# A change to a kernel

A Trainium2 kernel in raw Bass. Each change is traced through the code before it is run; then its result is given, and at the end why.

## The inputs

From the reference program:

~~~python
kernel_name = 'mk_decoder_preln_d1_seqx_r8_5a46d4'
~~~

The reference program's inputs, by name, type and shape:

~~~text
x: float32 [32, 128, 128]
ctx_1024: float32 [32, 128, 128]
L0_attn_W_attn: float32 [384, 128]
L0_attn_b_attn: float32 [384]
L0_attn_W_proj: float32 [128, 128]
L0_attn_b_proj: float32 [128]
L0_xattn_Wk: float32 [128, 128]
L0_xattn_Wv: float32 [128, 128]
L0_xattn_bv: float32 [128]
L0_xattn_Wq: float32 [128, 128]
L0_xattn_bq: float32 [128]
L0_xattn_Wo: float32 [128, 128]
L0_xattn_bo: float32 [128]
L0_ffn_router_w: float32 [8, 128]
L0_ffn_w_gate: float32 [8, 128, 256]
L0_ffn_w_up: float32 [8, 128, 256]
L0_ffn_w_down: float32 [8, 256, 128]
L0_ffn_sw_gate: float32 [128, 256]
L0_ffn_sw_up: float32 [128, 256]
L0_ffn_sw_down: float32 [256, 128]
L0_ffn_gate_w: float32 [1, 128]
~~~

## The kernel

This version passes the check below. Parts that the changes do not touch are left out, as marked.

~~~python
from contextlib import ExitStack
import concourse.bass as bass
from concourse import mybir
fp32 = mybir.dt.float32
fp32r = mybir.dt.float32r
bf16 = mybir.dt.bfloat16
u32 = mybir.dt.uint32
ALU = mybir.AluOpType
ACT = mybir.ActivationFunctionType
AX = mybir.AxisListType
B = 32
T = 128
C = 128
NH = 16
HD = C // NH
GB = 4
NG = B // GB
HJ = 4
NJ = NH // HJ
HR = 3 * HD
KR = HJ * HR
VW = 32
E = 8
FF = 256
NE = E + 1
FT = FF // 128
# ... lines 27 to 30 left out
REG = B * T + T
TILES = 2 * B + E - 1
SPARE = E - 1
XROWS = E * REG + SPARE * T
TRASH = 2 * B * T
RW = 132
RK = 33
AHEAD = 4
XL = 8
ORDER = [
# ... lines 41 to 48 left out
    ("router", -7, None, None),
# ... lines 50 to 65 left out
    ("scatter", -11, None, 1),
    ("scatter", -10, None, 3),
    ("rstd_ffn", -6, None, None),
    ("attn_out", -3, None, None),
    ("turn_xprobs", -5, None, None),
    ("values", -2, None, None),
# ... lines 72 to 78 left out
    ("norm_xattn", -3, None, None),
    ("scores", 0, 2, None),
    ("scores", 0, 3, None),
    ("project", 2, 0, 0),
    ("xproject", -4, None, None),
    ("scores_t", -1, 0, None),
    ("project", 2, 4, 0),
    ("project", 2, 2, 0),
    ("project", 2, 7, 0),
    ("xout", -5, None, None),
    ("scores_t", -1, 1, None),
# ... lines 90 to 107 stand in the diff
ROUTE_CONSTS = 4 + 2 * E + 4
CONSTS = 8
STORES = 3
W_LOADS = 16
BANK = {"turn_xprobs": 1, "turn_x": 2, "turn_y": 1, "xproject": 2, "attn_out": 2, "values": 0,
        "xscores": 2, "turn_ffn": 1, "xout": 3, "turn_max": 3, "project_v": 3, "tall_sums": 0,
        "router": 1, "turn_x2": 0, "ranks": 0, "project": (0, 1, 1, 3, 3, 3, 2, 2)}
SETUP_FILLS = (1, 1, 1, 1)
def bank_fills():
    count, fill = list(SETUP_FILLS), {}
    for item in [x for s in range(FIRST_SLOT, END_SLOT) for x in timeline(s)]:
# ... lines 119 to 126 left out
def build(nc, x, ctx_in, W_attn, b_attn, W_proj, b_proj, Wk, Wv, bv, Wq, bq, Wo, bo, router_w,
          w_gate, w_up, w_down, sw_gate, sw_up, sw_down, gate_w, rope, lo_sign, out):
    ctx = ExitStack()
    with ctx:
        def sb(name, shape, dt=fp32):
            return ctx.enter_context(nc.sbuf_tensor(name, shape, dt))
        def sem(name):
            return ctx.enter_context(nc.semaphore(name))
        res = sb("res", [T, B, C])
        x3T = sb("x3T", [C, B * T])
        t_qk = sb("t_qk", [128, 2 * NJ, GB * T])
        qk_stack = sb("qk_stack", [128, 4, 2 * NJ, T], fp32r)
        wide = sb("wide", [128, 2 * E * 2 * FF], fp32r)
        q_slots = wide[0:KR + 1, 0:4 * NJ * HJ * T].rearrange("p (r j i t) -> p r j i t", r=4, j=NJ, i=HJ)
        wgu_hi = wide[:, 0:E * 2 * FF].rearrange("p (e f) -> p e f", e=E)
        wgu_lo = wide[:, E * 2 * FF:].rearrange("p (e f) -> p e f", e=E)
        k_slots = sb("k_slots", [KR, 2, NJ, HJ, T], fp32r)
# ... lines 144 to 146 left out
        vst = sb("vst", [T, GB, NH, VW])
# ... lines 148 to 151 left out
        yu = sb("yu", [T, NJ * T])
# ... lines 153 to 172 left out
        glog = sb("glog", [T, B])
        cwg = sb("cwg", [T, B])
# ... lines 175 to 185 left out
        wgs_hi = sb("wgs_hi", [128, 2 * FF], fp32r)
        wgs_lo = sb("wgs_lo", [128, 2 * FF], fp32r)
# ... lines 188 to 194 left out
        padpos = sb("padpos", [T, E], u32)
# ... lines 196 to 201 left out
        bqk = sb("bqk", [KR, 2 * NJ])
# ... lines 203 to 206 left out
        wqk_hi = sb("wqk_hi", [C, 2 * NJ, KR], fp32r)
        wqk_lo = sb("wqk_lo", [C, 2 * NJ, KR], fp32r)
# ... lines 209 to 216 left out
        flat = probs[:].rearrange("p r h t -> p (r h t)")
        raw = flat[:, 0:12 * C].rearrange("p (k c) -> p k c", c=C)
        wa = raw[:, 0:3, :]
        wsq = raw[:, 3:8, :]
        bcol = raw[:, 8:10, :]
        wqkT = raw[:, 10:12, :]
        brow = flat[0:1, 12 * C:12 * C + 2 * NJ * KR].rearrange("p (k r) -> p k r", r=KR)
        h_all = flat[:, 0:2 * FT * 512].rearrange("p (r f t) -> p r f t", r=2, f=FT)
        silu = flat[:, 2 * FT * 512:3 * FT * 512].rearrange("p (f t) -> p f t", f=FT)
        kcol = sb("kcol", [T, 1])
        ids = sb("ids", [T, 1], u32)
# ... lines 228 to 233 stand in the diff
        padrow = t_flat[:, XL * RW:(XL + E + SPARE) * RW].rearrange("p (n c) -> p n c", c=RW)
        padrow_i = padrow.bitcast(u32)
        xe_hi = qk_stack[:, 0, 0:4, :]
        xe_lo = qk_stack[:, 0, 4:8, :]
        yload = wide[:, 0:B * 2 * C].bitcast(fp32).rearrange("p (b r) -> p b r", b=B)
        vflat = vst[:].rearrange("p u h v -> p (u h v)")
        xsilu = vflat[:, 0:768].rearrange("p (n f) -> p n f", n=3)
        xh = vflat[:, 768:1536].rearrange("p (n f) -> p n f", n=3)
        xhT = flat[:, 3 * FT * 512:3 * FT * 512 + 768].rearrange("p (n f) -> p n f", n=3)
        ybuf = ctx_t
        cmp32 = vflat[:, 1536:1536 + E * 32].rearrange("p (e k) -> p e k", e=E)
        xs = nc.dram_tensor("xs", (XROWS, RW), fp32).ap()
        ys = nc.dram_tensor("ys", (TRASH + (E + SPARE) * T, C), fp32).ap()
# ... lines 247 to 249 left out
        x_in = [sem("x_in0"), sem("x_in1")]
        w_in = sem("w_in"); wd_in = sem("wd_in"); wgu_in = sem("wgu_in")
        ctx_loaded = [sem(f"ctx_loaded{i}") for i in range(4)]
        out_written = sem("out_written")
        filled = [sem(f"bank_filled{i}") for i in range(SHARED)]
        drained = [sem(f"bank_drained{i}") for i in range(SHARED)]
        const_ready = sem("const_ready"); pool_step = sem("pool_step"); setup_done = sem("setup_done")
        dve_step = sem("dve_step"); q_cleared = sem("q_cleared"); act_step = sem("act_step")
        x_stats = sem("x_stats"); x_rstd = sem("x_rstd"); x_centred = sem("x_centred"); x_normed = sem("x_normed")
        x_part = sem("x_part"); x_ln = sem("x_ln"); xhi_done = sem("xhi_done"); xT_split = sem("xT_split")
        xbias_added = sem("xbias_added")
        rounded = sem("rounded"); stacked = sem("stacked");
        q_slotted = [sem(f"q_slotted{i}") for i in range(4)]; k_slotted = [sem(f"k_slotted{i}") for i in range(4)]
        scored = sem("scored"); maxed = sem("maxed"); scored_t = sem("scored_t")
        max_placed = sem("max_placed"); exped = sem("exped"); probs_ready = sem("probs_ready")
        y_inverse = sem("y_inverse")
        x1_part = sem("x1_part"); x1_stats = sem("x1_stats"); x1_ln = sem("x1_ln"); x1_rstd = sem("x1_rstd")
        x1b_ready = sem("x1b_ready"); xn2_ready = sem("xn2_ready"); xneg_ready = sem("xneg_ready")
        x_inverse = sem("x_inverse")
        x2_part = sem("x2_part"); x2_stats = sem("x2_stats"); x2_ln = sem("x2_ln"); x2_rstd = sem("x2_rstd"); x2_centred = sem("x2_centred")
        xn3_ready = sem("xn3_ready");
        topped = sem("topped"); centred = sem("centred"); route_exped = sem("route_exped")
        ranked = sem("ranked"); routed = sem("routed"); scattered = [sem("scattered0"), sem("scattered1")]
        rows_copied = sem("rows_copied"); pool_const = sem("pool_const"); padded = sem("padded"); pad_in = sem("pad_in")
        tables = sem("tables"); table_ready = sem("table_ready"); pad_ready = sem("pad_ready")
        tabled = sem("tabled"); route_step = sem("route_step"); consts_cast = sem("consts_cast"); wgs_in = sem("wgs_in")
        wgs_split = sem("wgs_split"); wgu_hi_done = sem("wgu_hi_done"); wgu_split = sem("wgu_split")
        xb_split = sem("xb_split"); xb_hi_done = sem("xb_hi_done")
        gate_done = sem("gate_done"); up_done = sem("up_done"); silu_done = sem("silu_done"); h_ready = sem("h_ready")
        down_done = sem("down_done"); mixed = sem("mixed")
        xloaded = [sem(f"xloaded{i}") for i in range(XL)]
        xe_turned = sem("xe_turned"); xe_hi_done = sem("xe_hi_done"); xe_split = sem("xe_split")
# ... lines 282 to 288 stand in the diff
                self.engine = engine
            def ge(self, s, n):
                if n > 0:
                    self.engine.wait_ge(s, n)
            def bank_free(self, item):
                bank, n = FILL[item]
                if n:
                    self.engine.wait_ge(drained[bank], n)
                return PM[bank]
            def bank_filled(self, item):
# ... lines 299 to 301 left out
            def bank_read(self, item):
                if item[1] < 0:
                    return
                bank, n = FILL[item]
                self.engine.wait_ge(drained[bank], n + 1)
            def run(self, stages):
                for s in range(FIRST_SLOT, END_SLOT):
# ... lines 309 to 314 left out
        def _(sp):
# ... lines 316 to 330 left out
            sp.dma_start(res[:, GB:B, :], x[GB:B].rearrange("b t c -> t b c")).then_inc(x_in[1], 16)
# ... lines 332 to 336 left out
            for k, m in enumerate((sw_gate, sw_up)):
                sp.dma_start(wgs_raw[:, k * FF:(k + 1) * FF], m).then_inc(wgs_in, 16)
            def turn_x2(b):
                if b + 4 >= B:
                    return
                w.bank_read(("turn_x2", b))
                sp.dma_start(ctx_t[:, b % 4, :], ctx_in[b + 4])\
                    .then_inc(ctx_loaded[b % 4], 16)
            def stack_lo(b):
                w.ge(stacked, b + 1)
# ... lines 347 to 349 left out
                w.ge(scored, NJ * (b - 1))
                for i in range(HJ):
                    r = slice(HR * i, HR * (i + 1))
                    sp.dma_start(k_slots[r, b % 2, :, i, :].bitcast(fp32), qk_stack[r, b % 4, NJ:, :].bitcast(fp32)).then_inc(k_slotted[b % 4], 16)
                w.ge(scored_t, NJ * (b - 3))
                for i in range(HJ):
                    r = slice(HR * i, HR * (i + 1))
                    sp.dma_start(q_slots[r, b % 4, :, i, :].bitcast(fp32), qk_stack[r, b % 4, 0:NJ, :].bitcast(fp32)).then_inc(q_slotted[b % 4], 16)
            def turn_max(b):
                w.bank_read(("turn_max", b))
                if b < 4:
                    sp.wait_ge(q_cleared, 1)
                w.ge(scored_t, NJ * (b - 3))
# ... lines 363 to 377 stand in the diff
            sp.wait_ge(table_ready, 1)
            for i in range(TILES):
                if i >= XL:
                    sp.wait_ge(y_written[(i - XL) % 4], 16 * ((i - XL) // 4 + 1))
                row = sp.value_load(tabrow[0:1, 1, i:i + 1], min_val=0, max_val=XROWS - T)
                sp.dma_start(xload[:, i % XL, :], xs[bass.ds(row, T), :]).then_inc(xloaded[i % XL], 16)
            for k in range(4):
                sp.wait_ge(y_written[k], 16 * len(range(k, TILES, 4)))
            for g in range(NG):
                sp.dma_start(yload[:, g * GB:(g + 1) * GB, :],
                             ys[g * GB * T * 2:(g + 1) * GB * T * 2, :].rearrange("(u t k) c -> t u (k c)", u=GB, t=T))\
                    .then_inc(y_loaded[g], 16)
            for g in range(NG):
                sp.wait_ge(y_both, g + 1)
                sp.dma_start(out[g * GB:(g + 1) * GB].rearrange("b t c -> t b c"), res[:, g * GB:(g + 1) * GB, :])\
                    .then_inc(out_written, 16)
            sp.wait_ge(out_written, 16 * NG)
        @block.gpsimd
        def _(pool):
# ... lines 397 to 407 left out
            for m in (ident, ident16):
                const(pool.memset(m[:], 0.0))
                const(pool.affine_select(out=m[:], in_=m[:], compare_op=ALU.not_equal, fill=1.0, base=0,
                                         pattern=[[-1, 128]], channel_multiplier=1))
            const(pool.memset(causal[:], 0.0))
            const(pool.affine_select(out=causal[:], in_=causal[:], compare_op=ALU.is_ge, fill=MASKED, base=0,
                                     pattern=[[0, HJ], [-1, T]], channel_multiplier=1))
# ... lines 415 to 417 left out
            const(pool.memset(vst[:], 0.0))
            const(pool.memset(vst[:, :, :, HD:HD + 1], 1.0))
            assert consts[0] == CONSTS + STORES
            const(pool.memset(tri16[:], 1.0))
            const(pool.affine_select(out=tri16[:], in_=tri16[:], compare_op=ALU.is_gt, fill=0.0, base=0,
                                     pattern=[[1, 128]], channel_multiplier=-1))
# ... lines 424 to 429 left out
            const(pool.iota(rowid[:], pattern=[[1, 2], [2 * T, GB]], base=0, channel_multiplier=2))
            const(pool.iota(ids[:], pattern=[[0, 1]], base=0, channel_multiplier=1))
            pool.iota(ramps[:], pattern=[[128, 32]], base=0, channel_multiplier=0).then_inc(const_ready, 1)
            def norm_x(g):
                w.ge(x_rstd, g + 1)
                w.bank_read(("turn_x", g - 1))
                part = res[:, g * GB:(g + 1) * GB, :]
                pool.tensor_tensor(xn1[:], part, mv1[:, :, 0:1].broadcast_to([T, GB, C]), ALU.subtract).then_inc(x_centred, 1)
# ... lines 438 to 443 left out
                pool.tensor_tensor(part, part, bias1[:].rearrange("p (a c) -> p a c", a=1).broadcast_to([T, GB, C]), ALU.add)\
                    .then_inc(xbias_added, 1)
            def norm_xattn(b):
                w.ge(x1_rstd, b + 1)
                w.bank_read(("turn_x2", b - 1))
                pool.tensor_scalar(xn2[:], x1[:, b % 4, :], mv2[:, 0:1], rs2[:, 0:1], ALU.subtract, ALU.mult)\
                    .then_inc(xn2_ready, 1)
            def norm_ffn(b):
                g, u = b // GB, b % GB
                row = xrow[:, g % 2, 0, u, 0:C]
                w.ge(x2_rstd, b + 1)
                w.ge(scattered[g % 2], 16 * 2 * GB * (g // 2))
                pool.tensor_tensor(row, res[:, b, :], mv3[:, 0:1].broadcast_to([T, C]), ALU.subtract).then_inc(x2_centred, 1)
                w.ge(x2_centred, b + 1)
                pool.tensor_tensor(row, row, rs3[:, 0:1].broadcast_to([T, C]), ALU.mult).then_inc(xn3_ready, 1)
            def scatter(b):
                g, u = b // GB, b % GB
                w.ge(routed, g + 1)
                for k in range(2):
                    pool.indirect_dma_start(out=xs, out_offset=bass.IndirectOffsetOnAxis(ap=posu[:, g % 2, k, u:u + 1], axis=0),
                                            in_=xrow[:, g % 2, k, u, :], in_offset=None).then_inc(scattered[g % 2], 16)
            def scores_t(b, j):
                w.ge(exped, NJ * b + j + 1)
                part = probs[:, b % 2, j * HJ:(j + 1) * HJ, :]
                pool.affine_select(out=part, in_=part, compare_op=ALU.is_ge, fill=0.0, base=0,
                                   pattern=[[0, HJ], [1, T]], channel_multiplier=-1).then_inc(probs_ready, 1)
            def attn_out(b):
# ... lines 471 to 494 stand in the diff
            pe.wait_ge(const_ready, CONSTS)
            pe.wait_ge(w_in, 16 * W_LOADS)
            pe.wait_ge(dve_step, 1)
            for k in range(3):
                pe.transpose(PM[0][:, k * C:(k + 1) * C], wa[:, k, :], ident[:])
            pe.transpose(PM[0][:, 3 * C:4 * C], wsq[:, 0, :], ident[:]).then_inc(filled[0], 1)
            pe.transpose(PM[1][:, 0:C], wsq[:, 4, :], ident[:])
            for k in range(2 * NJ):
                pe.matmul(PM[1][0:KR, 2 * C + k:2 * C + k + 1], brow[:, k, :], one_row[:, 0:1], start=True, stop=True)
            pe.transpose(PM[1][:, C:C + NE], wr[:], ident[0:NE, 0:NE]).then_inc(filled[1], 1)
# ... lines 505 to 519 left out
            def project(g, n):
                col = (n + NJ) % (2 * NJ)
# ... lines 522 to 536 left out
            def scores(b, j):
                n = NJ * b + j
# ... lines 539 to 544 left out
            def turn_max(b):
                bank = w.bank_free(("turn_max", b))
                w.ge(maxed, NJ * (b + 1))
                pe.transpose(bank[0:NH, 0:T], negmax[:, b % 2, :], ident[:]).then_inc(put_bank(("turn_max", b)), 1)
            def scores_t(b, j):
                n = NJ * b + j
# ... lines 551 to 554 left out
                pe.matmul(PT[j % 2][:], qk_stack[0:KR + 1, b % 4, NJ + j, :], q_slots[:, b % 4, j].rearrange("p a t -> p (a t)"),
                          start=True, stop=True).then_inc(scored_t, 1)
            def values(b):
                bank = w.bank_free(("values", b))
                w.ge(probs_ready, NJ * (b + 1))
                w.bank_read(("project_v", b))
                for j in range(NJ):
                    for i in range(HJ):
                        h = j * HJ + i
                        mm = pe.matmul(bank[VW * i:VW * (i + 1), j * T:(j + 1) * T], vst[:, b % 4, h, :],
                                       probs[:, b % 2, h, :], start=True, stop=True, skip_group_check=True)
                mm.then_inc(put_bank(("values", b)), 1)
            def tall_sums(b):
                bank = w.bank_free(("tall_sums", b))
                w.bank_read(("values", b))
                for j in range(NJ):
                    mm = pe.transpose(bank[:, j * T:(j + 1) * T], yu[:, j * T:(j + 1) * T], ident[:])
                mm.then_inc(put_bank(("tall_sums", b)), 1)
            def turn_y(b):
                bank = w.bank_free(("turn_y", b))
                w.bank_read(("tall_sums", b))
                pe.transpose(bank[:, 0:T], yn[:], ident[:]).then_inc(put_bank(("turn_y", b)), 1)
            def attn_out(b):
                bank = w.bank_free(("attn_out", b))
                w.bank_read(("turn_y", b))
                pe.matmul(bank[:, 0:C], ynT[:], wpT[:], start=True, stop=True).then_inc(put_bank(("attn_out", b)), 1)
# ... lines 581 to 587 left out
            def xproject(b):
                bank = w.bank_free(("xproject", b))
                w.bank_read(("turn_x2", b))
# ... lines 591 to 593 left out
            def xscores(b):
                bank = w.bank_free(("xscores", b))
                w.bank_read(("xproject", b))
                pe.matmul(bank[:, 0:T], qa[:], xcT[:, b % 2, 1, :], start=True, stop=True)\
                    .then_inc(put_bank(("xscores", b)), 1)
            def turn_xprobs(b):
                bank = w.bank_free(("turn_xprobs", b))
                w.bank_read(("xscores", b))
                pe.transpose(bank[:, 0:T], xprobs[:], ident[:]).then_inc(put_bank(("turn_xprobs", b)), 1)
            def xout(b):
                bank = w.bank_free(("xout", b))
                w.bank_read(("turn_xprobs", b))
                pe.matmul(bank[:, 0:C], xprobsT[:], cm[:, b % 2, :], start=True, stop=True)\
                    .then_inc(put_bank(("xout", b)), 1)
# ... lines 608 to 611 left out
            def router(b):
                bank = w.bank_free(("router", b))
                w.bank_read(("turn_ffn", b))
                pe.matmul(bank[:, 0:NE], x3T[:, b * T:(b + 1) * T], wrT[:], start=True, stop=True).then_inc(put_bank(("router", b)), 1)
            def ranks(g):
                bank = w.bank_free(("ranks", g))
# ... lines 618 to 621 left out
                pe.matmul(bank[:, GB * E:GB * E + E], ones16[:], nxt, start=True, stop=True).then_inc(put_bank(("ranks", g)), 1)
            def gate_up(g):
                k = g % 2
                pe.wait_ge(xb_split, g + 1)
                if g == 0:
                    pe.wait_ge(wgs_split, 1)
                    pe.wait_ge(maxed, NJ * B)
                    pe.wait_ge(exped, NJ * B)
                if g == AHEAD:
                    pe.wait_ge(xe_h, TILES)
                    pe.wait_ge(xe_split, TILES)
                for f in range(FT):
                    w.ge(h_ready, FT * (g - 1) + f + 1)
                    for dst, col, done in ((PS[f], f * 128, gate_done), (PT[f], FF + f * 128, up_done)):
                        for r, (a, m) in enumerate(((wgs_hi, xT_hi), (wgs_hi, xT_lo), (wgs_lo, xT_hi))):
                            mm = pe.matmul(dst[:], a[:, col:col + 128], m[:, k, :], start=(r == 0), stop=(r == 2))
                        mm.then_inc(done, 1)
            def down(g):
                pe.wait_ge(h_ready, FT * (g + 1))
                if g == 0:
                    pe.wait_ge(wd_in, 16 * NE)
                    for k in range(2):
                        pe.wait_ge(drained[k], FILLS[k])
                w.ge(mixed, g - 1)
                if g == AHEAD:
                    pe.wait_ge(xe_y, TILES)
                for f in range(FT):
                    for t in range(GB):
                        mm = pe.matmul(PM[g % 2][:, t * C:(t + 1) * C], h_all[:, g % 2, f, t * T:(t + 1) * T],
# ... lines 651 to 669 stand in the diff
                if i < 2:
                    pe.wait_ge(h_ready, FT * AHEAD)
                pe.transpose(PT[i % 2][:, 0:T], xload[:, i % XL, 0:C], ident[:]).then_inc(xe_turned, 1)
            def gates(i, e):
                w.ge(xe_split, i + 1)
                w.ge(xe_h, i - 1)
                if i == 0:
                    pe.wait_ge(wgu_split, E)
                for r, (a, m) in enumerate(((xe_hi, wgu_hi), (xe_hi, wgu_lo), (xe_lo, wgu_hi))):
                    mm = pe.matmul(PS[i % 2][:], a[:, i % 4, :], m[:, bass.ds(e, 1), :].rearrange("p a f -> p (a f)"),
# ... lines 680 to 687 left out
            def downs(i, e):
                w.ge(xe_hT, i + 1)
                w.ge(xe_y, i - 1)
                if i < 2:
                    pe.wait_ge(mixed, AHEAD)
                for f in range(FT):
                    mm = pe.matmul(PM[i % 2][:, 0:C], xhT[:, i % 3, f * 128:(f + 1) * 128],
                                   wd[:, bass.ds(e, 1), f, :].rearrange("p a c -> p (a c)"), start=(f == 0), stop=(f == FT - 1))
# ... lines 696 to 698 left out
            for s in range(TILES + 3):
                if s < TILES:
                    turn(s)
                if 0 <= s - 1 < TILES:
                    expert[s - 1] = pe.value_load(tabrow[0:1, 0, s - 1:s], min_val=0, max_val=E - 1)
# ... lines 704 to 708 left out
            for g in range(AHEAD, NG):
                gate_up(g)
                if g > AHEAD:
                    down(g - 1)
            down(NG - 1)
        @block.scalar
        def _(act):
            w = Waits(act)
            act.preload_act_table_set("natural_log_exp_and_others")
            def turn_max(b):
                bank, drain = w.bank_filled(("turn_max", b))
                w.ge(max_placed, 16 * b)
                act.activation(max_rows[:], bank[0:NH, 0:T], ACT.Copy).then_inc(drain, 1)
# ... lines 722 to 728 left out
            def turn_x(g):
                bank, drain = w.bank_filled(("turn_x", g))
                act.activation(xT_hi[:, 0, :], bank[:], ACT.Copy).then_inc(xhi_done, 1)
                act.activation(xT[:], bank[:], ACT.Copy).then_inc(drain, 1)
            def stacks(b):
                u = b % GB
                w.bank_read(("project", b // GB, 7))
                w.ge(scored_t, NJ * (b - 3))
                act.activation(qk_stack[0:KR, b % 4], t_qk[0:KR, :, u * T:(u + 1) * T], ACT.Copy).then_inc(rounded, 1)
            def project_v(b):
# ... lines 739 to 741 left out
                act.activation(vst[:, b % 4, :, 0:HD], bank[:, 0:C].rearrange("p (h d) -> p h d", d=HD), ACT.Copy)\
                    .then_inc(drain, 1)
            def scores_t(b, j):
                w.ge(scored_t, NJ * b + j + 1)
                act.activation(probs[:, b % 2, j * HJ:(j + 1) * HJ, :].rearrange("p a t -> p (a t)"), PT[j % 2][:], ACT.Exp)\
                    .then_inc(exped, 1)
            def values(b):
                bank, drain = w.bank_filled(("values", b))
                w.bank_read(("tall_sums", b - 1))
                act.activation(yu[:], bank[:], ACT.Copy).then_inc(drain, 1)
            def turn_y(b):
                bank, drain = w.bank_filled(("turn_y", b))
                w.bank_read(("attn_out", b - 1))
                act.activation(ynT[:], bank[:, 0:T], ACT.Copy).then_inc(drain, 1)
# ... lines 756 to 760 left out
            def turn_x2(b):
                bank, drain = w.bank_filled(("turn_x2", b))
                act.activation(xcT[:, b % 2].rearrange("p a t -> p (a t)"), bank[:, 0:2 * T], ACT.Copy).then_inc(drain, 1)
            def xproject(b):
                bank, drain = w.bank_filled(("xproject", b))
                w.bank_read(("xout", b - 2))
                act.activation(qa[:], bank[:, 0:T], ACT.Identity, bias=bqA[:, 0:1])
                act.activation(cm[:, b % 2, :], bank[:, T:2 * T], ACT.Copy).then_inc(drain, 1)
            def xscores(b):
                bank, drain = w.bank_filled(("xscores", b))
                w.ge(xneg_ready, b + 1)
                w.bank_read(("turn_xprobs", b - 1))
                w.ge(x_inverse, b - 1)
                act.activation(xprobs[:], bank[:, 0:T], ACT.Exp, bias=xneg[:, 0:1], accum_out=xsum[:, b % 2, :]).then_inc(drain, 1)
            def turn_xprobs(b):
                bank, drain = w.bank_filled(("turn_xprobs", b))
                w.bank_read(("xout", b - 1))
                act.activation(xprobsT[:], bank[:, 0:T], ACT.Copy).then_inc(drain, 1)
# ... lines 779 to 783 left out
            def turn_ffn(b):
                bank, drain = w.bank_filled(("turn_ffn", b))
                act.activation(x3T[:, b * T:(b + 1) * T], bank[:, 0:T], ACT.Copy).then_inc(drain, 1)
            def route(g):
                act.wait_ge(centred, g + 1)
                act.activation(mx9[:], mx9[:], ACT.Exp).then_inc(route_exped, 1)
            def split(g):
                w.ge(up_done, FT * (g - 1))
                act.activation(xT_hi[:, g % 2, :], x3T[:, g * GB * T:(g + 1) * GB * T], ACT.Copy).then_inc(xb_hi_done, 1)
            def silus(g):
                for f in range(FT):
# ... lines 795 to 814 stand in the diff
                act.activation(xe_hi[:, i % 4, :], PT[i % 2][:, 0:T], ACT.Copy).then_inc(xe_hi_done, 1)
            def gated(i):
                act.wait_ge(xe_gated, i + 1)
                w.ge(xe_h, i - 2)
                act.activation(xsilu[:, i % 3, :], PS[i % 2][:, 0:FF], ACT.Silu).then_inc(xe_silu, 1)
            def keep_y(i):
                act.wait_ge(xe_downed, i + 1)
                w.ge(y_written[i % 4], 16 * (i // 4))
                act.activation(ybuf[:, i % 4, :], PM[i % 2][:, 0:C], ACT.Copy).then_inc(xe_y, 1)
            for s in range(TILES + 4):
# ... lines 825 to 830 left out
            for g in range(AHEAD, NG):
                if g + 1 < NG:
# ... lines 833 to 835 left out
        def _(dve):
# ... lines 837 to 856 left out
            dve.memset(qk_stack[KR:KR + 1, :, NJ:, :].bitcast(fp32), 1.0)
# ... lines 858 to 863 left out
            dve.tensor_copy(bqk[:], PM[1][0:KR, 2 * C:2 * C + 2 * NJ])
# ... lines 865 to 874 left out
            dve.tensor_tensor(lo, wqk, hi.bitcast(fp32), ALU.subtract)
# ... lines 876 to 889 left out
            dve.tensor_tensor(wgs_lo[:], wgs_raw, wgs_hi[:].bitcast(fp32), ALU.subtract).then_inc(wgs_split, 1)
# ... lines 891 to 893 left out
            def turn_x(g):
                w.bank_read(("turn_x", g))
                w.ge(xhi_done, g + 1)
                dve.tensor_tensor(xT_lo[:, 0, :], xT[:], xT_hi[:, 0, :].bitcast(fp32), ALU.subtract).then_inc(xT_split, 1)
            def project(g, n):
                bank, drain = w.bank_filled(("project", g, n))
                col = (n + NJ) % (2 * NJ)
                w.ge(stacked, g * GB)
                dve.scalar_tensor_tensor(out=t_qk[0:KR, col, :].rearrange("p (u t) -> p u t", u=GB),
                                         in0=bank[0:KR, :].rearrange("p (u t) -> p u t", u=GB), scalar=bqk[:, col:col + 1],
                                         in1=ropes[:, col // NJ, :].rearrange("p (a t) -> p a t", a=1).broadcast_to([KR, GB, T]),
                                         op0=ALU.add, op1=ALU.mult).then_inc(drain, 1)
            def stack_lo(b):
                u = b % GB
                w.ge(rounded, b + 1)
                for k, cs in enumerate((slice(0, NJ), slice(NJ, 2 * NJ))):
                    part = qk_stack[0:KR, b % 4, cs, :]
                    ins = dve.scalar_tensor_tensor(out=part, in0=part.bitcast(fp32), scalar=lo_rows[:, k:k + 1],
                                                   in1=t_qk[0:KR, cs, u * T:(u + 1) * T], op0=ALU.mult, op1=ALU.add)
                ins.then_inc(stacked, 1)
            def scores(b, j):
                w.ge(scored, NJ * b + j + 1)
                if j == 0:
                    w.bank_read(("turn_max", b - 2))
                dve.reduce_max(negmax[:, b % 2, j * HJ:(j + 1) * HJ], PS[j % 2][:].rearrange("p (i t) -> p i t", i=HJ),
                               axis=AX.X, negate=True).then_inc(maxed, 1)
            def tall_sums(b):
# ... lines 921 to 924 left out
                w.bank_read(("turn_y", b - 1))
# ... lines 926 to 930 left out
            def attn_out(b):
                bank, drain = w.bank_filled(("attn_out", b))
# ... lines 933 to 935 left out
                dve.tensor_tensor(x1[:, b % 4, :], bank[:, 0:C], one(b), ALU.add).then_inc(drain, 1)
                w.bank_read(("attn_out", b))
# ... lines 938 to 941 left out
            def xscores(b):
                bank, _ = w.bank_filled(("xscores", b))
                w.bank_read(("xscores", b - 1))
                dve.reduce_max(xneg[:], bank[:, 0:T], axis=AX.X, negate=True).then_inc(xneg_ready, 1)
            def turn_xprobs(b):
                w.bank_read(("xscores", b))
                dve.reciprocal(xinv[:], xsum[:, b % 2, :]).then_inc(x_inverse, 1)
            def xout(b):
                bank, drain = w.bank_filled(("xout", b))
                w.ge(x_inverse, b + 1)
                w.ge(x1b_ready, b + 1)
                dve.scalar_tensor_tensor(out=one(b), in0=bank[:, 0:C], scalar=xinv[:, 0:1], in1=x1b[:, b % 4, :],
                                         op0=ALU.mult, op1=ALU.add).then_inc(drain, 1)
                w.bank_read(("xout", b))
# ... lines 956 to 959 left out
            def router(b):
                g, u = b // GB, b % GB
                bank, drain = w.bank_filled(("router", b))
# ... lines 963 to 966 left out
            ahead = [0]
            def rstep(ins):
                ahead[0] += 1
                ins.then_inc(route_step, 1)
                dve.wait_ge(route_step, ahead[0])
            def route(g):
                p = g % 2
                w.bank_read(("router", GB * (g + 1) - 1))
                m8, i8 = mx8[:, p], ix8[:, p]
                dve.tensor_scalar(mx9[:, :, E:NE], glog[:, g * GB:(g + 1) * GB].rearrange("p (u a) -> p u a", a=1), -1.0, None, ALU.mult)
                dve.tensor_tensor(mx9[:, :, 0:E], m8, m8[:, :, 0:1].broadcast_to([T, GB, E]), ALU.subtract).then_inc(centred, 1)
# ... lines 978 to 981 left out
                rstep(dve.tensor_tensor(selb[:], sel[:, 0], sel[:, 1], ALU.add))
                for u in range(GB):
                    nxt = cum[:, p, u + 1, :] if u + 1 < GB else cum[:, 1 - p, 0, :]
                    ins = dve.tensor_tensor(nxt, cum[:, p, u, :], selb[:, u, :], ALU.add)
# ... lines 986 to 990 left out
                dve.tensor_scalar(xrow_i[:, p, :, :, C + 1], rowid[:], float(2 * T * GB * g), None, ALU.add)
                dve.wait_ge(route_exped, g + 1)
                dve.tensor_scalar(cwg[:, g * GB:(g + 1) * GB].rearrange("p (u a) -> p u a", a=1), mx9[:, :, E:NE], 1.0, None, ALU.add)
                rstep(dve.reduce_sum(rsum[:], mx9[:, :, 0:E], axis=AX.X))
# ... lines 995 to 998 left out
            def ranks(g):
                p = g % 2
                bank, drain = w.bank_filled(("ranks", g))
                if g == NG - 1:
                    dve.tensor_copy(tab[:, 0, :], bank[:, GB * E:GB * E + E])
                rstep(dve.tensor_tensor(rank[:], bank[:, 0:GB * E].rearrange("p (u e) -> p u e", u=GB),
                                        eoff[:].rearrange("p (a e) -> p a e", a=1).broadcast_to([T, GB, E]), ALU.add))
                for k in range(2):
                    ins = dve.tensor_tensor(sel[:, k], sel[:, k], rank[:], ALU.mult)
                rstep(ins)
                rstep(dve.reduce_sum(posf[:], sel[:], axis=AX.X))
                dve.wait_ge(route_step, ahead[0])
                dve.tensor_copy(posu[:, p], posf[:]).then_inc(drain, 1)
                w.bank_read(("ranks", g))
                dve.memset(rsum[:], 0.0).then_inc(routed, 1)
                if g == NG - 1:
                    table()
            def table():
# ... lines 1017 to 1023 stand in the diff
                rstep(dve.reduce_sum(cnt, cmp32, axis=AX.X))
                rstep(dve.tensor_copy(end[:, 0:1], cnt[:, 0:1]))
                for e in range(1, E):
                    rstep(dve.tensor_tensor(end[:, e:e + 1], end[:, e - 1:e], cnt[:, e:e + 1], ALU.add))
                rstep(dve.tensor_scalar(rank[:, 0, :], end, kcol[:, 0:1], None, ALU.is_le))
                rstep(dve.tensor_tensor(rank[:, 1, :], rank[:, 0, :], cnt, ALU.mult))
                dve.reduce_sum(ek[:, 0:1], rank[:, 0, :], axis=AX.X)
                rstep(dve.reduce_sum(off[:, 0:1], rank[:, 1, :], axis=AX.X))
                rstep(dve.tensor_tensor(off[:, 0:1], kcol[:], off[:, 0:1], ALU.subtract))
                rstep(dve.tensor_scalar(off[:, 0:1], off[:, 0:1], float(T), None, ALU.mult))
                rstep(dve.scalar_tensor_tensor(out=off[:, 0:1], in0=ek[:, 0:1], scalar=float(REG), in1=off[:, 0:1],
                                               op0=ALU.mult, op1=ALU.add))
                dve.tensor_scalar(ek[:, 0:1], ek[:, 0:1], float(E - 1), None, ALU.min).then_inc(tables, 1)
            def split(g):
                dve.wait_ge(xb_hi_done, g + 1)
                w.ge(up_done, FT * (g - 1))
                dve.tensor_tensor(xT_lo[:, g % 2, :], x3T[:, g * GB * T:(g + 1) * GB * T], xT_hi[:, g % 2, :].bitcast(fp32), ALU.subtract)\
                    .then_inc(xb_split, 1)
            def hidden(g):
                for f in range(FT):
                    dve.wait_ge(silu_done, FT * g + f + 1)
                    dve.wait_ge(up_done, FT * g + f + 1)
                    w.ge(down_done, g - 1)
                    dve.tensor_tensor(h_all[:, g % 2, f, :], silu[:, f, :], PT[f][:], ALU.mult).then_inc(h_ready, 1)
            def mix(g):
                dve.wait_ge(down_done, g + 1)
                for t in range(GB):
                    part = res[:, g * GB + t, :]
# ... lines 1052 to 1070 stand in the diff
            def hidden_x(i):
                dve.wait_ge(xe_silu, i + 1)
                w.ge(xe_h_turned, i - 2)
                dve.scalar_tensor_tensor(out=xh[:, i % 3, :], in0=xsilu[:, i % 3, :], scalar=xload[:, i % XL, C:C + 1],
                                         in1=PS[i % 2][:, FF:2 * FF], op0=ALU.mult, op1=ALU.mult).then_inc(xe_h, 1)
            def keep_hT(i):
                dve.wait_ge(xe_h_turned, i + 1)
                w.ge(xe_downed, i - 2)
                dve.tensor_copy(xhT[:, i % 3, :], PM[2 + i % 2][:, 0:FF]).then_inc(xe_hT, 1)
            for s in range(TILES + 3):
                if s < TILES:
                    rest(s)
                if 0 <= s - 2 < TILES:
                    keep_hT(s - 2)
# ... lines 1085 to 1104 stand in the diff
         'L0_ffn_w_gate', 'L0_ffn_w_up', 'L0_ffn_w_down', 'L0_ffn_sw_gate', 'L0_ffn_sw_up', 'L0_ffn_sw_down',
         'L0_ffn_gate_w']
def lo_signs():
    import numpy as np
    term = np.arange(KR) // HD % 3
    return -np.stack([term == 2, term == 1], axis=1).astype(np.float32)
def rotary_factors():
    import numpy as np
    theta = (1.0 / np.float32(10000.0) ** (np.float32(2.0) * np.arange(HD // 2, dtype=np.float32) / HD)).astype(np.float32)
    ang = (np.arange(1, T + 1, dtype=np.float32)[None, :] * theta[:, None]).astype(np.float32)
    f = (np.cos(ang) + np.sin(ang)).astype(np.float32)
    f = f[np.arange(KR) % (HD // 2)]
    return np.stack([f * np.float32(QSCALE), f], axis=1).astype(np.float32)
def kernel(**inputs):
# ... lines 1119 to 1127 left out
    args.append(nc.dram_tensor("out_x", (B, T, C), fp32, kind="ExternalOutput").ap())
    build(nc, *args)
    return run_bass_kernel_spmd(nc, [arrays], core_ids=[0]).results[0]["out_x"]
~~~

## The check

Each version is built for the chip and then run in the instruction-level simulator with its race detector on. The run must end, and the outputs must be finite and agree with the reference within bounds. A version can fail by a data race, a semaphore race, a deadlock, NaN or inf, wrong values, a read of memory that it has not written, or a refusal by the build. The simulator fills memory that was never written with NaN and refuses most reads of bytes that still belong to an earlier tile.

## Change 1, to the kernel above

~~~diff
--- before.py
+++ after.py
@@ -90,18 +90,23 @@
     ("tall_sums", -2, None, None),
     ("scatter", -12, None, 0),
     ("scatter", -11, None, 2),
+    ("weights", -37, None, None),
+    ("gate_up", -38, None, None),
     ("route", -11, None, 0),
-    ("shared", -39, None, None),
     ("ranks", -11, None, 0),
+    ("hidden", -39, None, None),
+    ("down", -39, None, None),
+    ("mix", -39, None, None),
 ]
+LATE = {"weights": 2, "gate_up": AHEAD, "hidden": AHEAD, "down": AHEAD, "mix": AHEAD}
 GROUP_STAGES = ("norm_x_stats", "rstd_x", "norm_x", "turn_x", "project", "route", "ranks")
 FIRST_SLOT = -max(ahead for _, ahead, _, _ in ORDER)
-END_SLOT = B - min(ahead for name, ahead, _, _ in ORDER if name != "shared")
+END_SLOT = B - min(ahead for name, ahead, _, _ in ORDER if name not in LATE)
 def timeline(s):
     out = []
     for name, ahead, part, which in ORDER:
         b = s + ahead
-        if 0 <= b < (AHEAD if name == "shared" else B) and (which is None or b % GB == which):
+        if 0 <= b < LATE.get(name, B) and (which is None or b % GB == which):
             out.append((name, b // GB if name in GROUP_STAGES else b) + (() if part is None else (part,)))
     return out
 SHARED = 4
@@ -228,6 +233,8 @@
         ramps = sb("ramps", [T, 32], u32)
         wgs_raw = flat[:, 3072:3072 + 2 * FF]
         ramp32 = sb("ramp32", [T, 32])
+        ypair = x3T[:].rearrange("p (b c) -> p b c", b=B)
+        wgu_raw = [m[:, 0:4 * 2 * FF].rearrange("p (e f) -> p e f", e=4) for m in (vst[:].rearrange("p u h v -> p (u h v)"), flat)]
         t_flat = t_qk[:].rearrange("p a t -> p (a t)")
         xload = t_flat[:, 0:XL * RW].rearrange("p (n c) -> p n c", c=RW)
         xload_i = xload.bitcast(u32)
@@ -282,7 +289,7 @@
         xe_gated = sem("xe_gated"); xe_silu = sem("xe_silu"); xe_h = sem("xe_h"); xe_h_turned = sem("xe_h_turned")
         xe_hT = sem("xe_hT"); xe_downed = sem("xe_downed"); xe_y = sem("xe_y")
         y_written = [sem(f"y_written{i}") for i in range(4)]
-        y_loaded = [sem(f"y_loaded{i}") for i in range(NG)]; y_added = sem("y_added"); y_both = sem("y_both")
+        y_loaded = [sem(f"y_loaded{i}") for i in range(NG)]; y_paired = sem("y_paired"); y_both = sem("y_both")
         block = ctx.enter_context(nc.Block())
         class Waits:
             def __init__(self, engine):
@@ -363,15 +370,18 @@
                 sp.dma_start(q_slots[KR:KR + 1, b % 4].rearrange("p j i t -> p (j i) t").bitcast(fp32), max_rows[:].bitcast(fp32))\
                     .then_inc(max_placed, 16)
             w.run(dict(turn_x2=turn_x2, stack_lo=stack_lo, turn_max=turn_max))
-            sp.wait_ge(stacked, B)
-            sp.wait_ge(rounded, B)
+            w.bank_read(("values", B - 1))
             for e in range(E):
                 for k, m in enumerate((w_gate[e], w_up[e])):
-                    sp.dma_start(t_qk[:, e, k * FF:(k + 1) * FF], m).then_inc(wgu_in, 16)
+                    sp.dma_start(wgu_raw[e // 4][:, e % 4, k * FF:(k + 1) * FF], m).then_inc(wgu_in, 16)
             sp.wait_ge(pad_ready, 2)
             for j in range(SPARE):
                 sp.dma_start(xs[E * REG + j * T:E * REG + (j + 1) * T, :], padrow[:, E + j, :]).then_inc(pad_in, 16)
             sp.wait_ge(pad_in, 16 * SPARE)
+            sp.wait_ge(tables, 1)
+            for e in range(E):
+                row = sp.value_load(padpos[0:1, e:e + 1], min_val=0, max_val=XROWS - T)
+                sp.dma_start(xs[bass.ds(row, T), :], padrow[:, e, :]).then_inc(padded, 16)
             sp.wait_ge(scattered[0], 16 * 2 * GB * NG // 2)
             sp.wait_ge(scattered[1], 16 * 2 * GB * NG // 2)
             sp.wait_ge(padded, 16 * E)
@@ -471,24 +481,26 @@
                 w.bank_read(("attn_out", b))
                 w.bank_read(("xout", b - 4))
                 pool.tensor_tensor(x1b[:, b % 4, :], x1[:, b % 4, :], bias2[:], ALU.add).then_inc(x1b_ready, 1)
+            def weights(n):
+                for e in range(4 * n, 4 * n + 4):
+                    pool.wait_ge(wgu_hi_done, e + 1)
+                    pool.tensor_tensor(wgu_lo[:, e, :], wgu_raw[e // 4][:, e % 4, :], wgu_hi[:, e, :].bitcast(fp32), ALU.subtract).then_inc(wgu_split, 1)
+                if n == 0:
+                    pool.wait_ge(stacked, B)
+                    pool.memset(padrow, 0.0).then_inc(pad_ready, 1)
+                    pool.wait_ge(pad_ready, 1)
+                    pool.iota(padrow_i[:, :, C + 1], pattern=[[T, E + SPARE]], base=TRASH, channel_multiplier=1).then_inc(pad_ready, 1)
             w.run({"norm_x": norm_x, "norm_xattn": norm_xattn, "norm_ffn": norm_ffn, "scores_t": scores_t,
-                   "attn_out": attn_out, "scatter": scatter})
-            for e in range(E):
-                pool.wait_ge(wgu_hi_done, e + 1)
-                pool.tensor_tensor(wgu_lo[:, e, :], t_qk[:, e, :], wgu_hi[:, e, :].bitcast(fp32), ALU.subtract).then_inc(wgu_split, 1)
-            pool.wait_ge(wgu_split, E)
-            pool.memset(padrow, 0.0).then_inc(pad_ready, 1)
-            pool.wait_ge(pad_ready, 1)
-            pool.iota(padrow_i[:, :, C + 1], pattern=[[T, E + SPARE]], base=TRASH, channel_multiplier=1).then_inc(pad_ready, 1)
-            pool.wait_ge(pad_ready, 2)
-            pool.wait_ge(tables, 1)
-            for e in range(E):
-                pool.indirect_dma_start(out=xs, out_offset=bass.IndirectOffsetOnAxis(ap=padpos[:, e:e + 1], axis=0),
-                                        in_=padrow[:, e, :], in_offset=None).then_inc(padded, 16)
+                   "attn_out": attn_out, "scatter": scatter, "weights": weights})
             for i in range(TILES):
                 pool.wait_ge(xe_y, i + 1)
                 pool.indirect_dma_start(out=ys, out_offset=bass.IndirectOffsetOnAxis(ap=xload_i[:, i % XL, C + 1:C + 2], axis=0),
                                         in_=ybuf[:, i % 4, :], in_offset=None).then_inc(y_written[i % 4], 16)
+            for g in range(NG):
+                pool.wait_ge(y_loaded[g], 16)
+                pool.wait_ge(xb_split, g + 1)
+                pool.tensor_tensor(ypair[:, g * GB:(g + 1) * GB, :], yload[:, g * GB:(g + 1) * GB, 0:C],
+                                   yload[:, g * GB:(g + 1) * GB, C:2 * C], ALU.add).then_inc(y_paired, 1)
         @block.tensor
         def _(pe):
             w = Waits(pe)
@@ -651,19 +663,14 @@
                                        wd[:, E, f, :], start=(f == 0 and t == 0), stop=(f == FT - 1 and t == GB - 1),
                                        skip_group_check=True)
                 mm.then_inc(down_done, 1)
-            def shared(g):
-                gate_up(g)
-                if g:
-                    down(g - 1)
             w.run(dict(turn_x=turn_x, project=project, project_v=project_v, scores=scores, turn_max=turn_max, scores_t=scores_t,
                        values=values, tall_sums=tall_sums, turn_y=turn_y, attn_out=attn_out, turn_x2=turn_x2,
                        xproject=xproject, xscores=xscores, turn_xprobs=turn_xprobs, xout=xout, turn_ffn=turn_ffn,
-                       router=router, ranks=ranks, shared=shared))
+                       router=router, ranks=ranks, gate_up=gate_up, down=down))
             pe.wait_ge(tables, 2)
             for k in range(2):
                 mm = pe.matmul(PM[2][0:1, k * 128:(k + 1) * 128], tab[:, 2 + k, 0:1], ident[:], start=True, stop=True)
             mm.then_inc(tabled, 1)
-            down(AHEAD - 1)
             def turn(i):
                 pe.wait_ge(xloaded[i % XL], 16 * (i // XL + 1))
                 w.ge(xe_split, i - 1)
@@ -795,20 +802,22 @@
                     act.wait_ge(gate_done, FT * g + f + 1)
                     w.ge(h_ready, FT * (g - 1) + f + 1)
                     act.activation(silu[:, f, :], PS[f][:], ACT.Silu).then_inc(silu_done, 1)
-            def shared(g):
+            def weights(n):
+                for e in range(4 * n, 4 * n + 4):
+                    act.wait_ge(wgu_in, 16 * 2 * E)
+                    act.wait_ge(scored_t, NJ * B)
+                    act.activation(wgu_hi[:, e, :], wgu_raw[e // 4][:, e % 4, :], ACT.Copy).then_inc(wgu_hi_done, 1)
+            def gate_up(g):
                 if g == 0:
                     w.bank_read(("project", NG - 1, 7))
                     split(0)
+            def hidden(g):
                 silus(g)
                 split(g + 1)
-                for e in (2 * g, 2 * g + 1):
-                    act.wait_ge(wgu_in, 16 * 2 * E)
-                    act.wait_ge(scored_t, NJ * B)
-                    act.activation(wgu_hi[:, e, :], t_qk[:, e, :], ACT.Copy).then_inc(wgu_hi_done, 1)
             w.run(dict(turn_max=turn_max, rstd_x=rstd_x, turn_x=turn_x, stacks=stacks, project_v=project_v,
                        scores_t=scores_t, values=values, turn_y=turn_y, rstd_xattn=rstd_xattn, turn_x2=turn_x2,
                        xproject=xproject, xscores=xscores, turn_xprobs=turn_xprobs, rstd_ffn=rstd_ffn, turn_ffn=turn_ffn,
-                       route=route, shared=shared))
+                       route=route, weights=weights, gate_up=gate_up, hidden=hidden))
             def round_x(i):
                 act.wait_ge(xe_turned, i + 1)
                 w.ge(xe_gated, i - 3)
@@ -1017,7 +1026,7 @@
                 cnt, end, ek, off = (tab[:, k, :] for k in range(4))
                 rstep(dve.tensor_tensor(rank[:, 0, :], cnt, eoff[:], ALU.add))
                 dve.tensor_scalar(padpos[:], rank[:, 0, :], kcol[:, 0:1], None, ALU.add).then_inc(tables, 1)
-                w.bank_read(("values", B - 1))
+                dve.wait_ge(wgu_split, E)
                 rstep(dve.tensor_tensor(cmp32,
                                         cnt.rearrange("p (e a) -> p e a", a=1).broadcast_to([T, E, 32]),
                                         ramp32[:].rearrange("p (a k) -> p a k", a=1).broadcast_to([T, E, 32]), ALU.is_gt))
@@ -1052,19 +1061,19 @@
                     ins = dve.scalar_tensor_tensor(out=part, in0=PM[g % 2][:, t * C:(t + 1) * C], scalar=cwg[:, g * GB + t:g * GB + t + 1],
                                                    in1=part, op0=ALU.mult, op1=ALU.add)
                 ins.then_inc(mixed, 1)
-            def shared(g):
+            def gate_up(g):
                 if g == 0:
                     split(0)
+            def hidden_split(g):
+                if g == 0:
+                    dve.wait_ge(wgu_split, E)
                 hidden(g)
                 split(g + 1)
-                if g:
-                    mix(g - 1)
             w.run(dict(norm_x_stats=norm_x_stats, turn_x=turn_x, project=project, stack_lo=stack_lo,
                        scores=scores, tall_sums=tall_sums, attn_out=attn_out, xscores=xscores,
-                       turn_xprobs=turn_xprobs, xout=xout, router=router, route=route, ranks=ranks, shared=shared))
+                       turn_xprobs=turn_xprobs, xout=xout, router=router, route=route, ranks=ranks, gate_up=gate_up, hidden=hidden_split, mix=mix))
             dve.wait_ge(tabled, 1)
             dve.tensor_copy(tabrow[:].rearrange("p k t -> p (k t)"), PM[2][0:1, 0:2 * 128]).then_inc(table_ready, 1)
-            mix(AHEAD - 1)
             def rest(i):
                 dve.wait_ge(xe_hi_done, i + 1)
                 dve.tensor_tensor(xe_lo[:, i % 4, :], PT[i % 2][:, 0:T], xe_hi[:, i % 4, :].bitcast(fp32), ALU.subtract).then_inc(xe_split, 1)
@@ -1085,20 +1094,19 @@
                 if 0 <= s - 1 < TILES:
                     hidden_x(s - 1)
             def add_y(g):
-                dve.wait_ge(y_loaded[g], 16)
+                dve.wait_ge(y_paired, g + 1)
                 part = res[:, g * GB:(g + 1) * GB, :]
-                dve.tensor_tensor(part, part, yload[:, g * GB:(g + 1) * GB, 0:C], ALU.add).then_inc(y_added, 1)
-                dve.wait_ge(y_added, g + 1)
-                dve.tensor_tensor(part, part, yload[:, g * GB:(g + 1) * GB, C:2 * C], ALU.add).then_inc(y_both, 1)
+                dve.tensor_tensor(part, part, ypair[:, g * GB:(g + 1) * GB, :], ALU.add).then_inc(y_both, 1)
             for g in range(AHEAD, NG):
                 if g + 1 < NG:
                     split(g + 1)
                 hidden(g)
                 if g > AHEAD:
                     mix(g - 1)
+                    add_y(g - 1 - AHEAD)
             mix(NG - 1)
             dve.wait_ge(mixed, NG)
-            for g in range(NG):
+            for g in range(NG - AHEAD - 1, NG):
                 add_y(g)
 NAMES = ['x', 'ctx_1024', 'L0_attn_W_attn', 'L0_attn_b_attn', 'L0_attn_W_proj', 'L0_attn_b_proj', 'L0_xattn_Wk',
          'L0_xattn_Wv', 'L0_xattn_bv', 'L0_xattn_Wq', 'L0_xattn_bq', 'L0_xattn_Wo', 'L0_xattn_bo', 'L0_ffn_router_w',
~~~

### Trace

1. The diff, hunk by hunk.
 - ORDER: `shared` at -39 becomes `weights` -37, `gate_up` -38, then `route`, `ranks`, then `hidden`, `down`, `mix` at -39. LATE caps the trips; END_SLOT skips LATE names.
 - Buffers: `ypair` over `x3T`; `wgu_raw` over `vst` and `flat` (`probs`).
 - Semaphores: `y_added` becomes `y_paired`.
 - SP: raw weights now land in `wgu_raw` after `values` 31 is read; pad rows go out by direct DMAs at a row loaded from `padpos`.
 - Pool: `weights(n)` splits four experts; the pad fill of `t_qk` moves into n = 0; a final loop adds the `yload` halves into `ypair`.
 - PE: `gate_up` and `down` are separate stages; the trailing `down(AHEAD - 1)` goes.
 - ACT: `weights`, `gate_up`, `hidden`.
 - DVE: `table` waits `wgu_split`; `gate_up`, `hidden_split` and `mix` are stages; the trailing mix goes; `add_y` takes one add and starts earlier.

2. Slots. END_SLOT = 32 + 12 = 44, so s runs to 43. `weights`: s = 37, 38. `gate_up` 0 to 3: s = 38 to 41. `hidden`, `down`, `mix` 0 to 3: s = 39 to 42. `route` and `ranks` have offset -11 and which = 0, so group 7 (b = 28) falls in s = 39. All LATE trips fit before 44. For s = 39 the tail of the timeline is: `gate_up` 1, `route` 7, `ranks` 7, `hidden` 0, `down` 0, `mix` 0.

3. `wgu_raw` sizes. `vst` holds 4·16·32 = 2048 fp32 per partition, and four experts need 4·512 = 2048: an exact fit. The second part is `flat[:, 0:2048]`, the same columns as `h_all` (2·2·512 = 2048). `silu` is at 2048:3072, clear of it. Who last reads `vst` and `probs`? PE `values(31)`; SP waits `w.bank_read(("values", B - 1))`, the drain of its output, so the reads are done. Who overwrites `wgu_raw`? `h_all` by DVE `hidden(0)` and `cmp32` by `table`, both behind `dve.wait_ge(wgu_split, E)`, and later `xsilu` and `xh`, behind PE's wait for `wgu_split` in `gates(0)`; Pool's split is the last reader and follows `wgu_hi_done`. This closes.

4. `wgu_split` for `table()`: it needs Pool `weights` 0 and 1 (s = 37, 38), which need ACT `weights`, which wait `wgu_in` = 16·2·8 = 256 and `scored_t` = 128. SP issues those loads after its run, whose last stages are tied to b = 31 and do not need the late stages. Pool's `scatter` of group 7 comes in slots 40 and 41, after `weights`. No cycle here.

5. `gate_up(0)`, s = 38. PE waits `xb_split` 1. ACT `gate_up(0)` runs `split(0)`, incrementing `xb_hi_done`; DVE `gate_up(0)` runs `split(0)` and increments `xb_split` to 1. For g = 0 the thresholds `FT * (g - 1) + f + 1` are -1 and 0, skipped by `if n > 0`. `gate_up(0)` can proceed.

6. `gate_up(1)`, s = 39. PE executes `pe.wait_ge(xb_split, g + 1)` with g = 1: it needs 2. Where is the second increment? DVE's `split` is the only place with `.then_inc(xb_split, 1)`, and its calls are `gate_up` (only `if g == 0`), `hidden_split` (`split(g + 1)`) and the loop after the run. So the second comes from `hidden_split(0)`. That stage is in s = 39 too, but later: DVE's order there is `gate_up(1)` (no instructions), `route(7)`, `ranks(7)`, `hidden_split(0)`.

7. Can DVE reach `hidden_split(0)` before PE passes `gate_up(1)`? `ranks(7)` begins with `bank, drain = w.bank_filled(("ranks", g))`, and its next instruction, `dve.tensor_copy(tab[:, 0, :], bank[...])`, reads the bank. The fill is made by PE's `ranks(7)`: `.then_inc(put_bank(("ranks", g)), 1)`. On PE that stage follows `gate_up(1)` in the same slot, and PE's instruction stream stops at the wait of step 6.

8. Could an earlier fill satisfy that count? `ranks` uses bank 0, with `values`, `tall_sums`, `turn_x2` and two `project` parts. `ranks(7)` in slot 39 comes after `tall_sums(31)` in slot 34, and `values` and projection come earlier still. Its fill is therefore the newest on bank 0, and the count cannot be met without it. The body of `bank_filled` is left out; its counterpart `bank_read` shows counts taken from FILL per item. The inner lines of `run` are left out as well, but `bank_fills` walks `timeline(s)` and every engine gets that one order.

9. A second edge of the same cycle: in `gate_up(1)`, f = 0, `w.ge(h_ready, FT * (g - 1) + f + 1)` needs 1. `h_ready` comes from `hidden(0)` on DVE, also behind `ranks(7)`. So even a ready `xb_split` would leave the cycle in place.

10. Was the cycle in the former code? There `shared(0)` stood in slot 39 before `ranks(7)`, and PE issued only `gate_up(0)` in it, while DVE's `shared(0)` did its split and hidden before `ranks`. `gate_up(1)` came in slot 40, after PE `ranks(7)`. The new offset -38 puts `gate_up(1)` ahead of `ranks(7)` on PE while `hidden(0)` lies behind it on DVE.

11. Remaining places. The pad fill waits `stacked` B, by which time every `t_qk` reader of the lo pass is done, and `stacked` follows `rounded` for ACT's read. SP's pad DMAs wait `tables` 1 and `pad_ready` 2. `ypair` overwrites group g of `x3T` behind `xb_split` g + 1, which follows both split readers. PE's `router` and other readers of these areas are earlier in order. `add_y` covers 0 to 2 inside the loop and 3 to 7 after. None of these is reached before the stop.

12. Weighing. PE waits in `gate_up(1)` for DVE `hidden_split(0)`; DVE waits in `ranks(7)` for PE `ranks(7)`, queued behind `gate_up(1)`. Each engine has its own in-order instruction stream synchronised only by semaphores, as the Trainium skill's architecture page states, so no schedule escapes. No earlier fault was found: the new buffers are guarded up to slot 39. The forecast is a deadlock at slot 39, on every run.

Verdict before the run: it deadlocks (chance of passing: 3 in 100).

### Result

The version deadlocked.

~~~text
DeadlockException: Deadlock detected!
simulate(): machine quiescent with 10 timeline(s) still parked — deadlock:
  Core 0: PE waits for DVE, DVE waits for PE.
  Core 0: PE is stuck at I-6237 (EventSemaphore, just before kernel.py:649): xb_split (Sem185) is 1 and must be >= 2. DVE I-14312 (TensorTensor, kernel.py:1049) would add 1, but comes 32 instructions after I-14254, where DVE is stuck; 6 more instructions would add to it.
  Core 0: DVE is stuck at I-14254 (TensorCopy, kernel.py:1012): bank_filled0 (Sem110) is 112 and must be >= 113. PE I-6255 (Matmult, kernel.py:634) would add 1, but comes 16 instructions after I-6237, where PE is stuck.
  Core 0: PL is stuck at I-2766 (RegisterMove, just before kernel.py:473): routed (Sem168) is 7 and must be >= 8. DVE I-14265 (Memset, kernel.py:1022) would add 1, but comes 7 instructions after I-14254, where DVE is stuck.
  Core 0: SP is stuck at I-619 (TensorLoad, kernel.py:383): tables (Sem175) is 0 and must be >= 1. DVE I-14268 (TensorScalarPtr, kernel.py:1028) would add 1, but comes 9 instructions after I-14254, where DVE is stuck; 1 more instruction would add to it.
  Core 0: ACT is stuck at I-11481 (EventSemaphore, just before kernel.py:804
~~~

## Trying a fix

Steps 6 to 8 found it: PE's `xb_split` wait (1, needs 2) is `gate_up(1)`; DVE's `bank_filled0` wait (112, needs 113) is `ranks(7)`. ORDER must list `gate_up` after `ranks`; moving that line also cures step 9 and keeps the one-slot lead.

~~~diff
--- before.py
+++ after.py
@@ -92,7 +92,7 @@
     ("scatter", -11, None, 2),
     ("weights", -37, None, None),
-    ("gate_up", -38, None, None),
     ("route", -11, None, 0),
     ("ranks", -11, None, 0),
+    ("gate_up", -38, None, None),
     ("hidden", -39, None, None),
     ("down", -39, None, None),
~~~

In slot 39, PE now issues `ranks(7)` before `gate_up(1)`, so DVE can finish `table` and `hidden_split(0)`, which raises `xb_split` to 2. `gate_up(0)` still runs in slot 38, and `down(0)` follows both. Bank counts do not change, since `gate_up` fills no shared bank. The remaining risk is what the deadlock hid: SP's pad-row loads from `padpos`, the `ypair` overlay and the earlier `add_y`. Their printed waits appear to close, so a pass is likely. Chance of passing: 82 in 100.

The patched version passed the check.

The run confirms that PE and DVE no longer wait on each other and that the hidden parts, with the `padpos` loads and `ypair`, pass together; the patched version was not run on a chip. The patch cures the fault and gives up only the place of `gate_up(1)` ahead of `ranks(7)` in slot 39. "ORDER must list `gate_up` after `ranks`" is too strong: offset -39 at the old place would also break this ring.

## Why change 1 failed

An engine runs its stages in the order of `timeline(s)`, so a wait can be met only by an increment that does not itself lie behind a later stage of the waiting engine. That order is fixed by ORDER and by the offsets.

Before the change, the single entry `shared` at -39 kept `split(g + 1)` in the trip before `gate_up(g + 1)`, and `ranks(7)` stood between trips 0 and 1 on both PE and DVE.

A chip would hang too (not run): each engine has its own instruction stream synchronised only by semaphores, and the Trainium skill's page on debugging hangs lists an unsatisfiable set of waits as a cause.

The trace in hindsight. The forecast was right, and steps 6 and 7 decided it.

Step 8 is false in two numbers. "two `project` parts": the tuple (0, 1, 1, 3, 3, 3, 2, 2) puts one part on bank 0. "`tall_sums(31)` in slot 34": offset -2 gives slot 33. Step 8 also rested on the left-out offset of `turn_x2` and the body of `bank_filled`. The fills of bank 0 are 1 setup + 32 `values` + 32 `tall_sums` + 32 `turn_x2` + 8 `project` + 8 `ranks` = 113, so the 112 in the message leaves just the fill of `ranks(7)` missing.

Step 11 is false in "None of these is reached before the stop". Pool stands at `routed`, after `weights`, and SP at the load from `padpos`, whose wait on `tables` lies past `pad_in`, so the pad fill had run. Its reading that the new buffers are guarded agrees with the pass of the patched version.

To carry over. When a fused stage is split and its parts get different offsets in one shared per-engine order, write out the order for each engine, including the slots in which a stage that comes only every few slots falls, such as `ranks` here. Check that no wait of an earlier stage needs an increment that lies behind a wait for a later stage of the same engine.
